# A change to a kernel

A Trainium2 kernel in raw Bass. Each change is traced through the code before it is run; then its result is given, and at the end why.

## The inputs

From the reference program:

~~~python
kernel_name = 'mk_adj_resnorm_d2_adj_r2_888a3c'
~~~

The reference program's inputs, by name, type and shape:

~~~text
x: float32 [32, 256, 256]
adj: bool [32, 256, 256]
L0_gnn_Wq: float32 [256, 256]
L0_gnn_Wk: float32 [256, 256]
L0_gnn_Wv: float32 [256, 256]
L0_gnn_Wo: float32 [256, 256]
L0_gnn_bo: float32 [256]
L1_gnn_gamma: float32 [256]
L1_gnn_beta: float32 [256]
L1_gnn_w_qkv: float32 [1536, 256]
L1_gnn_w_out: float32 [256, 512]
L1_gnn_b_out: float32 [256]
~~~

## The kernel

This version passes the check below.

~~~python
from contextlib import ExitStack
import numpy as np
import concourse.bass as bass
from concourse import mybir
GRAPHS, NODES, DIM = 32, 256, 256
P = 128
CH = NODES // P
HEAD = 64
HEADS = (4, 8)
PAIRS = (2, 4)
SLOTS = PAIRS[0] + PAIRS[1]
INNER = (HEADS[0] * HEAD, HEADS[1] * HEAD)
PROJ = (3, 6)
EPS = 1e-5
SCALE = HEAD ** -0.5
MASKED0 = float(np.finfo(np.float32).max)
MASKED1 = 1e9 / SCALE
LARGEST = 3.0e38
BEFORE = (
    (("xt", 0, 0, 1),),
    (("proj", 0, 0, 1),),
    (("proj", 1, 2, -1),),
    (),
    (("wo", 0, 0, 0),),
    (("wo", 1, 0, -2),),
)
AFTER = (
    (("ht", 1, 0, -1),),
    (("proj", 1, 0, -1), ("proj", 1, 1, -1)),
    (("proj", 1, 3, -1),),
    (("proj", 0, 1, 1),),
    (("proj", 1, 4, -1), ("proj", 1, 5, -1)),
    (("proj", 0, 2, 1),),
)
SLOT = ((0, 0, 0), (0, 0, 1), (1, -2, 3), (1, -1, 0), (1, -1, 1), (1, -1, 2))
def slot_of(k):
    layer, d, pair = SLOT[k % SLOTS]
    return layer, d + k // SLOTS, pair
def bank_users():
    users = []
    for k in range(SLOTS):
        layer, d, pair = slot_of(k - 2)
        users += [*BEFORE[k], ("pv", layer, pair, d), *AFTER[k]]
    return users
USERS = bank_users()
BANKS = 4
ORDER_L1 = ("q", 0), ("k", 0), ("q", 1), ("k", 1), ("v", 0), ("v", 1)
ORDER_L0 = ("q", 0), ("k", 0), ("v", 0)
class Step:
    def __init__(self, t=None, r=None, j=None, first=None):
        self.t, self.r, self.j = t, r, j
        self.first = first
    def has(self, d):
        return self.r is not None or 0 <= self.t + d < GRAPHS
    def parity(self, d):
        return ((self.t if self.r is None else self.j) + d) % 2
    def graph(self, d):
        return self.t + d if self.r is None else self.r * 2 + (self.j + d)
    def count(self, per, d, n):
        if self.r is None:
            return per * (self.t + d) + n
        assert 2 * per * self.first + per * (self.j + d) + n > 0
        return self.r * (2 * per) + (per * (self.j + d) + n)
    def head(self, unit, hh):
        layer, d, pair = unit
        return self.count(HEADS[layer], d, 2 * pair + hh + 1)
    def dma(self, d):
        if self.r is None:
            return 16 * ((self.t + d) // 2 + 1)
        return self.r * 16 + 16 * ((self.j + d) // 2 + 1)
    def hold(self, eng, held):
        if self.r is not None:
            eng.sem_inc(held, 1)
def build(nc, x, adj, wq0, wk0, wv0, wo0, bo0, gamma, beta, wqkv1, wo1, bo1, out):
    f32, f32r, u8 = mybir.dt.float32, mybir.dt.float32r, mybir.dt.uint8
    ALU, ACT = mybir.AluOpType, mybir.ActivationFunctionType
    x_v = x.rearrange("b (c p) e -> b p c e", p=P)
    adj_v = adj.rearrange("b (c p) j -> b p c j", p=P)
    out_v = out.rearrange("b (c p) e -> b p c e", p=P)
    ctx = ExitStack()
    with ctx:
        def sb(name, shape, dt=f32):
            return ctx.enter_context(nc.sbuf_tensor(name, shape, dt))
        def sem(name):
            return ctx.enter_context(nc.semaphore(name))
        W_NAMES = ("q0", "k0", "v0", "o0", "qkv1", "o1")
        SPLIT_AT = {"start": W_NAMES[0:3], (-1, 5): ("o0",), (0, 3): ("qkv1",), (0, 4): ("o1",)}
        W_SHAPE = {"q0": (CH, INNER[0]), "k0": (CH, INNER[0]), "v0": (CH, INNER[0]), "o0": (INNER[0] // P, DIM),
                   "qkv1": (CH, 3 * INNER[1]), "o1": (INNER[1] // P, DIM)}
        W_DRAM = {"q0": wq0, "k0": wk0, "v0": wv0, "o0": wo0, "qkv1": wqkv1, "o1": wo1}
        w_raw = {n: sb(f"w_raw_{n}", [P, *W_SHAPE[n]]) for n in W_NAMES}
        w_hi = {n: sb(f"w_hi_{n}", [P, *W_SHAPE[n]], f32r) for n in W_NAMES}
        w_lo = {n: sb(f"w_lo_{n}", [P, *W_SHAPE[n]], f32r) for n in W_NAMES}
        ident = sb("ident", [P, P])
        minus_half = sb("minus_half", [P, CH])
        gamma_sb = sb("gamma_sb", [P, CH])
        beta_sb = sb("beta_sb", [P, CH])
        bias_sb = [sb(f"bias_sb{n}", [P, DIM]) for n in range(2)]
        x_in = [sb(f"x_in{i}", [P, CH, DIM]) for i in range(2)]
        adj_in = [sb(f"adj_in{i}", [P, CH, NODES], u8) for i in range(2)]
        mask = [[sb(f"mask{n}_{i}", [P, CH, NODES]) for i in range(2)] for n in range(2)]
        xt_hi = [sb(f"xt_hi{n}", [P, CH, NODES], f32r) for n in range(2)]
        xt_lo = [sb(f"xt_lo{n}", [P, CH, NODES], f32r) for n in range(2)]
        ht = sb("ht", [P, CH, NODES])
        qk_hi = [{c: sb(f"{c}_hi{n}", [P, PAIRS[n], NODES], f32r) for c in "qk"} for n in range(2)]
        qk_lo = [{c: sb(f"{c}_lo{n}", [P, PAIRS[n], NODES], f32r) for c in "qk"} for n in range(2)]
        v_hi = [sb(f"v_hi{n}", [P, CH, HEADS[n] * P], f32r) for n in range(2)]
        v_lo = [sb(f"v_lo{n}", [P, CH, HEADS[n] * P], f32r) for n in range(2)]
        ot_hi = [sb(f"ot_hi{n}", [P, PAIRS[n], NODES], f32r) for n in range(2)]
        ot_lo = [sb(f"ot_lo{n}", [P, PAIRS[n], NODES], f32r) for n in range(2)]
        probs = [sb(f"probs{i}", [P, 2, CH, NODES]) for i in range(2)]
        negmax = [sb(f"negmax{i}", [P, 2, CH]) for i in range(2)]
        sums = [sb(f"sums{i}", [P, 2, CH]) for i in range(2)]
        rsums = [sb(f"rsums{i}", [P, 2, CH]) for i in range(2)]
        pt_hi = [sb(f"pt_hi{i}", [P, 2, CH, NODES], f32r) for i in range(2)]
        pt_lo = [sb(f"pt_lo{i}", [P, 2, CH, NODES], f32r) for i in range(2)]
        y = [sb(f"y{n}", [P, CH, DIM]) for n in range(2)]
        x1 = sb("x1", [P, CH, DIM])
        h = sb("h", [P, CH, DIM])
        x1_b = [sb(f"x1_b{i}", [P, CH, DIM]) for i in range(2)]
        out_sb = [sb(f"out_sb{i}", [P, CH, DIM]) for i in range(2)]
        bn = [sb(f"bn{n}", [P, CH, 6]) for n in range(3)]
        stats = [sb(f"stats{n}", [P, CH, 2]) for n in range(3)]
        var_eps = [sb(f"var_eps{n}", [P, CH]) for n in range(3)]
        rstd = [sb(f"rstd{n}", [P, CH]) for n in range(3)]
        ln_in, ln_out = (y[0], x1, y[1]), (x1, h, None)
        banks = [ctx.enter_context(nc.psum_tensor(f"bank{i}", [P, 512], f32)) for i in range(8)]
        s_ps, t_ps, m_ps = banks[0:2], banks[2:4], banks[4:8]
        w_loaded = {n: sem(f"w_loaded_{n}") for n in W_NAMES}
        vec_loaded = sem("vec_loaded")
        x_loaded = [sem(f"x_loaded{i}") for i in range(2)]
        adj_loaded = [sem(f"adj_loaded{i}") for i in range(2)]
        out_stored = [sem(f"out_stored{i}") for i in range(2)]
        w_hi_done = sem("w_hi_done")
        w_lo_done = sem("w_lo_done")
        zeros_done = sem("zeros_done")
        ident_zeroed = sem("ident_zeroed")
        consts_done = sem("consts_done")
        dve_held, pool_held = sem("dve_held"), sem("pool_held")
        def by_layer(name):
            return [sem(f"{name}{n}") for n in range(2)]
        s_done = by_layer("s_done")
        t_done = by_layer("t_done")
        pv_done = by_layer("pv_done")
        proj_done = by_layer("proj_done")
        wo_done = by_layer("wo_done")
        xt_done = by_layer("xt_done")
        max_done = by_layer("max_done")
        rsum_done = by_layer("rsum_done")
        pt_lo_done = by_layer("pt_lo_done")
        ot_lo_done = by_layer("ot_lo_done")
        proj_lo_done = by_layer("proj_lo_done")
        xt_lo_done = by_layer("xt_lo_done")
        exp_done = by_layer("exp_done")
        pt_hi_done = by_layer("pt_hi_done")
        ot_hi_done = by_layer("ot_hi_done")
        proj_hi_done = by_layer("proj_hi_done")
        xt_hi_done = by_layer("xt_hi_done")
        ht_done = sem("ht_done")
        y_done = by_layer("y_done")
        probs_done = by_layer("probs_done")
        mask_sel = sem("mask_sel")
        mask_done = by_layer("mask_done")
        xb_done = by_layer("xb_done")
        bn_done = [sem(f"bn_done{n}") for n in range(3)]
        stats_done = [sem(f"stats_done{n}") for n in range(3)]
        var_done = [sem(f"var_done{n}") for n in range(3)]
        rstd_done = [sem(f"rstd_done{n}") for n in range(3)]
        ln_done = [sem(f"ln_done{n}") for n in range(3)]
        FIRST = 2
        LAST = (GRAPHS - 2) // 2
        def iterations(eng, body):
            for t in range(-1, 2 * FIRST):
                body(Step(t=t))
            with eng.Fori(FIRST, LAST) as r:
                for j in range(2):
                    body(Step(r=r, j=j, first=FIRST))
            for t in range(2 * LAST, GRAPHS + 3):
                body(Step(t=t))
        def before(step, k):
            for k in range(k - 1, k - 1 - 4 * SLOTS, -1):
                layer, d, pair = slot_of(k)
                if step.has(d):
                    return layer, d, pair
            return None
        def last_reader(step, n):
            for back in range(5):
                same = [m for m in range(len(USERS)) if m % BANKS == n % BANKS and (back or m < n)]
                for m in reversed(same):
                    name, layer, which, d = USERS[m]
                    d -= back
                    if step.has(d):
                        return {"pv": (ot_lo_done[layer], step.count(PAIRS[layer], d, which + 1)),
                                "proj": (proj_lo_done[layer], step.count(PROJ[layer], d, which + 1)),
                                "wo": (y_done[layer], step.count(1, d, 1)),
                                "xt": (xt_lo_done[0], step.count(1, d, 1)),
                                "ht": (ht_done, step.count(1, d, 1))}[name]
            return None
        def tasks_of(k):
            n = sum(len(BEFORE[i]) + 1 + len(AFTER[i]) for i in range(k))
            m = n + len(BEFORE[k])
            return ([(n + i, u) for i, u in enumerate(BEFORE[k])], m,
                    [(m + 1 + i, u) for i, u in enumerate(AFTER[k])])
        def v_place(v, layer, at, bank):
            if layer:
                return (v[1][:, at, :].rearrange("p (g d) -> p g d", d=P)[:, :, 0:HEAD],
                        bank[:].rearrange("p (g d) -> p g d", d=HEAD))
            return (v[0][:].rearrange("p c (g d) -> p (c g) d", d=P)[:, :, 0:HEAD],
                    bank[:].rearrange("p (g d) -> p g d", d=HEAD))
        block = ctx.enter_context(nc.Block())
        @block.sync
        def _(sp):
            def body(step):
                if step.has(1):
                    par = step.parity(1)
                    if step.has(-1):
                        sp.wait_ge(y_done[0], step.count(1, -1, 1))
                    sp.dma_start(x_in[par][:], x_v[step.graph(1)]).then_inc(x_loaded[par], 16)
                    if step.has(-1):
                        sp.wait_ge(mask_done[0], step.count(1, -1, 1))
                    if step.has(-1):
                        sp.wait_ge(mask_done[1], step.count(1, -1, 1))
                    sp.dma_start(adj_in[par][:], adj_v[step.graph(1)]).then_inc(adj_loaded[par], 16)
                if step.t == -1:
                    sp.dma_start(gamma_sb[:], gamma.rearrange("(c p) -> p c", p=P), allow_slow_non_contiguous=True).then_inc(vec_loaded, 16)
                    sp.dma_start(beta_sb[:], beta.rearrange("(c p) -> p c", p=P), allow_slow_non_contiguous=True).then_inc(vec_loaded, 16)
                    for b_sb, b in zip(bias_sb, (bo0, bo1)):
                        sp.dma_start(b_sb[:], b.rearrange("(a n) -> a n", a=1).broadcast_to([P, DIM])).then_inc(vec_loaded, 16)
                if step.has(-3):
                    par = step.parity(-3)
                    sp.wait_ge(ln_done[2], step.count(1, -3, 1))
                    sp.dma_start(out_v[step.graph(-3)], out_sb[par][:]).then_inc(out_stored[par], 16)
            iterations(sp, body)
            for s in out_stored:
                sp.wait_ge(s, 16 * GRAPHS // 2)
        @block.tensor
        def _(pe):
            def three(ps, a_hi, a_lo, b_hi, b_lo, start, stop):
                nc.tensor.matmul(ps, a_hi, b_hi, start=start, stop=False)
                nc.tensor.matmul(ps, a_hi, b_lo, start=False, stop=False)
                return nc.tensor.matmul(ps, a_lo, b_hi, start=False, stop=stop)
            def scores(step, k):
                layer, d, pair = slot_of(k)
                if not step.has(d):
                    return
                pe.wait_ge(proj_lo_done[layer], step.count(PROJ[layer], d, 2 if pair < 2 else 4))
                if prev := before(step, k):
                    pe.wait_ge(max_done[prev[0]], step.head(prev, 1))
                q, kk = (qk_hi[layer]["q"], qk_lo[layer]["q"]), (qk_hi[layer]["k"], qk_lo[layer]["k"])
                parts = ((0, 0), (0, 1), (1, 0))
                for ic in range(CH):
                    for n, (a, b) in enumerate(parts):
                        for hh in range(2):
                            rows = slice(hh * HEAD, (hh + 1) * HEAD)
                            mm = nc.tensor.matmul(s_ps[hh][:, ic * NODES:(ic + 1) * NODES],
                                                  q[a][rows, pair, ic * P:(ic + 1) * P], kk[b][rows, pair, :],
                                                  start=n == 0, stop=n == 2)
                            if ic == CH - 1 and n == 2:
                                mm.then_inc(s_done[layer], 1)
            def transposes(step, k):
                layer, d, pair = slot_of(k)
                if not step.has(d):
                    return
                for hh in range(2):
                    pe.wait_ge(probs_done[layer], step.head((layer, d, pair), hh))
                    if prev := before(step, k):
                        pe.wait_ge(pt_lo_done[prev[0]], step.head(prev, hh))
                    for jc in range(CH):
                        for ic in range(CH):
                            o = jc * NODES + ic * P
                            mm = nc.tensor.transpose(t_ps[hh][:, o:o + P], probs[k % 2][:, hh, ic, jc * P:(jc + 1) * P],
                                                     ident[:])
                    mm.then_inc(t_done[layer], 1)
            def attend(step, k, n):
                layer, d, pair = slot_of(k)
                if not step.has(d):
                    return
                pe.wait_ge(pt_lo_done[layer], step.head((layer, d, pair), 1))
                pe.wait_ge(proj_lo_done[layer], step.count(PROJ[layer], d, PROJ[layer]))
                if reader := last_reader(step, n):
                    pe.wait_ge(*reader)
                ps = m_ps[n % BANKS][:, 0:NODES]
                for hh in range(2):
                    o = (2 * pair + hh) * P - hh * HEAD
                    for jc in range(CH):
                        mm = three(ps, v_hi[layer][:, jc, o:o + P], v_lo[layer][:, jc, o:o + P],
                                   pt_hi[k % 2][:, hh, jc, :], pt_lo[k % 2][:, hh, jc, :],
                                   hh == 0 and jc == 0, hh == 1 and jc == CH - 1)
                mm.then_inc(pv_done[layer], 1)
            def project(step, layer, which, d, n):
                what, at = (ORDER_L0, ORDER_L1)[layer][which]
                pe.wait_ge(xt_lo_done[layer], step.count(1, d, 1))
                if step.r is None:
                    pe.wait_ge(w_lo_done, 5 if layer else which + 1)
                if reader := last_reader(step, n):
                    pe.wait_ge(*reader)
                a_hi, a_lo = xt_hi[layer], xt_lo[layer]
                name = "qkv1" if layer else what + "0"
                w_at = "qkv".index(what) * INNER[1] if layer else 0
                bank = m_ps[n % BANKS]
                if what == "v":
                    for jc in (at,) if layer else range(CH):
                        ps = bank[:, 0:INNER[1]] if layer else bank[:, jc * INNER[0]:(jc + 1) * INNER[0]]
                        cols, rows = slice(w_at, w_at + INNER[layer]), slice(jc * P, (jc + 1) * P)
                        for c in range(CH):
                            mm = three(ps, a_hi[:, c, rows], a_lo[:, c, rows], w_hi[name][:, c, cols],
                                       w_lo[name][:, c, cols], c == 0, c == CH - 1)
                else:
                    for i in range(2):
                        ps, o = bank[:, i * NODES:(i + 1) * NODES], w_at + (2 * at + i) * P
                        for c in range(CH):
                            mm = three(ps, w_hi[name][:, c, o:o + P], w_lo[name][:, c, o:o + P],
                                       a_hi[:, c, :], a_lo[:, c, :], c == 0, c == CH - 1)
                mm.then_inc(proj_done[layer], 1)
            def output_product(step, layer, d, n):
                pe.wait_ge(ot_lo_done[layer], step.count(PAIRS[layer], d, PAIRS[layer]))
                if step.r is None:
                    pe.wait_ge(w_lo_done, 6 if layer else 4)
                if reader := last_reader(step, n):
                    pe.wait_ge(*reader)
                name = f"o{layer}"
                for ic in range(CH):
                    ps, rows = m_ps[n % BANKS][:, ic * DIM:(ic + 1) * DIM], slice(ic * P, (ic + 1) * P)
                    for c in range(PAIRS[layer]):
                        mm = three(ps, ot_hi[layer][:, c, rows], ot_lo[layer][:, c, rows],
                                   w_hi[name][:, c, :], w_lo[name][:, c, :], c == 0, c == PAIRS[layer] - 1)
                mm.then_inc(wo_done[layer], 1)
            def transpose_rows(step, layer, d, n):
                if layer:
                    src = h
                    pe.wait_ge(ln_done[1], step.count(1, d, 1))
                else:
                    src = x_in[step.parity(d)]
                    pe.wait_ge(x_loaded[step.parity(d)], step.dma(d))
                if reader := last_reader(step, n):
                    pe.wait_ge(*reader)
                for c in range(CH):
                    for ic in range(CH):
                        o = c * NODES + ic * P
                        mm = nc.tensor.transpose(m_ps[n % BANKS][:, o:o + P], src[:, ic, c * P:(c + 1) * P], ident[:])
                mm.then_inc(xt_done[layer], 1)
            def task(step, n, user):
                name, layer, which, d = user
                if not step.has(d):
                    return
                if name == "proj":
                    project(step, layer, which, d, n)
                elif name == "wo":
                    output_product(step, layer, d, n)
                else:
                    transpose_rows(step, layer, d, n)
            pe.wait_ge(consts_done, 1)
            def body(step):
                for k in range(SLOTS):
                    first, pv, last = tasks_of(k)
                    scores(step, k)
                    for n, user in first:
                        task(step, n, user)
                    transposes(step, k - 1)
                    attend(step, k - 2, pv)
                    for n, user in last:
                        task(step, n, user)
            iterations(pe, body)
        @block.scalar
        def _(act):
            for n in W_NAMES:
                act.dma_start(w_raw[n][:], W_DRAM[n].rearrange("(c p) n -> p c n", p=P)).then_inc(w_loaded[n], 16)
            def split_weight(n):
                act.wait_ge(w_loaded[n], 16)
                nc.scalar.activation(w_hi[n][:], w_raw[n][:], ACT.Copy).then_inc(w_hi_done, 1)
            for n in SPLIT_AT["start"]:
                split_weight(n)
            def exponentials(step, k, hh):
                layer, d, pair = slot_of(k)
                if not step.has(d):
                    return
                act.wait_ge(max_done[layer], step.head((layer, d, pair), hh))
                for ic in range(CH):
                    e = nc.scalar.activation(probs[k % 2][:, hh, ic, :], probs[k % 2][:, hh, ic, :], ACT.Exp,
                                             bias=negmax[k % 2][:, hh, ic:ic + 1], scale=-1.0,
                                             accum_out=sums[k % 2][:, hh, ic:ic + 1])
                e.then_inc(exp_done[layer], 1)
            def transposed_hi(step, k):
                layer, d, pair = slot_of(k)
                if not step.has(d):
                    return
                for hh in range(2):
                    act.wait_ge(t_done[layer], step.head((layer, d, pair), hh))
                    nc.scalar.activation(pt_hi[k % 2][:, hh, :, :], t_ps[hh][:].rearrange("p (c i) -> p c i", c=CH),
                                         ACT.Copy).then_inc(pt_hi_done[layer], 1)
            def attended_hi(step, k, n):
                layer, d, pair = slot_of(k)
                if not step.has(d):
                    return
                act.wait_ge(pv_done[layer], step.count(PAIRS[layer], d, pair + 1))
                nc.scalar.activation(ot_hi[layer][:, pair, :], m_ps[n % BANKS][:, 0:NODES],
                                     ACT.Copy).then_inc(ot_hi_done[layer], 1)
            def task(step, n, user):
                name, layer, which, d = user
                if not step.has(d) or name == "wo":
                    return
                bank = m_ps[n % BANKS]
                if name == "proj":
                    act.wait_ge(proj_done[layer], step.count(PROJ[layer], d, which + 1))
                    what, at = (ORDER_L0, ORDER_L1)[layer][which]
                    if what == "v":
                        if step.r is None:
                            act.wait_ge(zeros_done, layer + 1)
                        dst, src = v_place(v_hi, layer, at, bank)
                    else:
                        dst, src = qk_hi[layer][what][:, 2 * at:2 * at + 2, :], bank[:].rearrange("p (c i) -> p c i", c=2)
                    nc.scalar.activation(dst, src, ACT.Copy).then_inc(proj_hi_done[layer], 1)
                elif name == "xt":
                    act.wait_ge(xt_done[0], step.count(1, d, 1))
                    nc.scalar.activation(xt_hi[0][:], bank[:].rearrange("p (c i) -> p c i", c=CH),
                                         ACT.Copy).then_inc(xt_hi_done[0], 1)
                else:
                    if step.r is None:
                        act.wait_ge(vec_loaded, 64)
                    act.wait_ge(xt_done[1], step.count(1, d, 1))
                    if step.has(d - 1):
                        act.wait_ge(xt_lo_done[1], step.count(1, d - 1, 1))
                    for c in range(CH):
                        a = nc.scalar.activation(ht[:, c, :], bank[:, c * NODES:(c + 1) * NODES], ACT.Identity,
                                                 bias=beta_sb[:, c:c + 1], scale=gamma_sb[:, c:c + 1])
                    a.then_inc(ht_done, 1)
            def body(step):
                for k in range(SLOTS):
                    first, pv, last = tasks_of(k)
                    exponentials(step, k, 0)
                    for n, user in first:
                        task(step, n, user)
                    exponentials(step, k, 1)
                    transposed_hi(step, k - 1)
                    attended_hi(step, k - 2, pv)
                    for n, user in last:
                        task(step, n, user)
                    if step.t is not None:
                        for n in SPLIT_AT.get((step.t, k), ()):
                            split_weight(n)
            iterations(act, body)
        @block.vector
        def _(dve):
            def split_weight(n):
                dve.wait_ge(w_hi_done, W_NAMES.index(n) + 1)
                nc.vector.tensor_tensor(w_lo[n][:], w_raw[n][:], w_hi[n][:].bitcast(f32),
                                        ALU.subtract).then_inc(w_lo_done, 1)
            for n in SPLIT_AT["start"]:
                split_weight(n)
            def maxima(step, k):
                layer, d, pair = slot_of(k)
                if not step.has(d):
                    return
                for hh in range(2):
                    if hh == 0:
                        dve.wait_ge(mask_done[layer], step.count(1, d, 1))
                    dve.wait_ge(s_done[layer], step.head((layer, d, pair), hh))
                    step.hold(dve, dve_held)
                    for ic in range(CH):
                        m = nc.vector.tensor_tensor_reduce(
                            out=probs[k % 2][:, hh, ic, :], in0=s_ps[hh][:, ic * NODES:(ic + 1) * NODES],
                            in1=mask[layer][step.parity(d)][:, ic, :], scale=-SCALE, scalar=LARGEST,
                            op0=ALU.add, op1=ALU.min, accum_out=negmax[k % 2][:, hh, ic:ic + 1])
                    m.then_inc(max_done[layer], 1)
            def reciprocal_sums(step, k, hh):
                layer, d, pair = slot_of(k)
                if not step.has(d):
                    return
                dve.wait_ge(exp_done[layer], step.head((layer, d, pair), hh))
                nc.vector.reciprocal(rsums[k % 2][:, hh, :], sums[k % 2][:, hh, :]).then_inc(rsum_done[layer], 1)
            def transposed_lo(step, k, hh):
                layer, d, pair = slot_of(k)
                if not step.has(d):
                    return
                dve.wait_ge(pt_hi_done[layer], step.head((layer, d, pair), hh))
                nc.vector.tensor_tensor(pt_lo[k % 2][:, hh, :, :], t_ps[hh][:].rearrange("p (c i) -> p c i", c=CH),
                                        pt_hi[k % 2][:, hh, :, :].bitcast(f32), ALU.subtract).then_inc(pt_lo_done[layer], 1)
            def attended_lo(step, k, n):
                layer, d, pair = slot_of(k)
                if not step.has(d):
                    return
                dve.wait_ge(ot_hi_done[layer], step.count(PAIRS[layer], d, pair + 1))
                nc.vector.tensor_tensor(ot_lo[layer][:, pair, :], m_ps[n % BANKS][:, 0:NODES],
                                        ot_hi[layer][:, pair, :].bitcast(f32), ALU.subtract).then_inc(ot_lo_done[layer], 1)
            def statistics(step, w, d):
                for ic in range(CH):
                    b = nc.vector.bn_stats(bn[w][:, ic, :], ln_in[w][:, ic, :])
                b.then_inc(bn_done[w], 1)
                dve.wait_ge(bn_done[w], step.count(1, d, 1))
                step.hold(dve, dve_held)
                for ic in range(CH):
                    b = nc.vector.bn_aggr(stats[w][:, ic, :], bn[w][:, ic, :])
                b.then_inc(stats_done[w], 1)
            def normalise(step, w, d):
                if not step.has(d):
                    return
                dst = ln_out[w] if w < 2 else out_sb[step.parity(d)]
                if w == 0:
                    if step.has(d - 1):
                        dve.wait_ge(xb_done[1], step.count(1, d - 1, 1))
                if w == 1:
                    if step.has(d - 1):
                        dve.wait_ge(xt_done[1], step.count(1, d - 1, 1))
                if w == 2:
                    if step.has(d - 2):
                        dve.wait_ge(out_stored[step.parity(d)], step.dma(d - 2))
                dve.wait_ge(rstd_done[w], step.count(1, d, 1))
                for ic in range(CH):
                    o = nc.vector.tensor_scalar(dst[:, ic, :], ln_in[w][:, ic, :], stats[w][:, ic, 0:1],
                                                rstd[w][:, ic:ic + 1], ALU.subtract, ALU.mult)
                o.then_inc(ln_done[w], 1)
            def task(step, n, user):
                name, layer, which, d = user
                if not step.has(d):
                    return
                bank = m_ps[n % BANKS]
                if name == "proj":
                    dve.wait_ge(proj_hi_done[layer], step.count(PROJ[layer], d, which + 1))
                    what, at = (ORDER_L0, ORDER_L1)[layer][which]
                    if what == "v":
                        (dst, src), (hi, _) = v_place(v_lo, layer, at, bank), v_place(v_hi, layer, at, bank)
                    else:
                        dst, src = qk_lo[layer][what][:, 2 * at:2 * at + 2, :], bank[:].rearrange("p (c i) -> p c i", c=2)
                        hi = qk_hi[layer][what][:, 2 * at:2 * at + 2, :]
                    nc.vector.tensor_tensor(dst, src, hi.bitcast(f32), ALU.subtract).then_inc(proj_lo_done[layer], 1)
                elif name == "xt":
                    dve.wait_ge(xt_hi_done[0], step.count(1, d, 1))
                    nc.vector.tensor_tensor(xt_lo[0][:], bank[:].rearrange("p (c i) -> p c i", c=CH),
                                            xt_hi[0][:].bitcast(f32), ALU.subtract).then_inc(xt_lo_done[0], 1)
                elif name == "ht":
                    dve.wait_ge(ht_done, step.count(1, d, 1))
                    nc.vector.tensor_copy(xt_hi[1][:], ht[:]).then_inc(xt_hi_done[1], 1)
                else:
                    res = x1_b[step.parity(d)] if layer else x_in[step.parity(d)]
                    dve.wait_ge(xb_done[layer], step.count(1, d, 1))
                    dve.wait_ge(wo_done[layer], step.count(1, d, 1))
                    nc.vector.tensor_tensor(y[layer][:], bank[:].rearrange("p (c i) -> p c i", c=CH), res[:],
                                            ALU.add).then_inc(y_done[layer], 1)
                    dve.wait_ge(y_done[layer], step.count(1, d, 1))
                    statistics(step, 2 * layer, d)
            def body(step):
                for k in range(SLOTS):
                    first, pv, last = tasks_of(k)
                    maxima(step, k)
                    if k == 0:
                        normalise(step, 1, -1)
                        normalise(step, 2, -3)
                    if k == 5 and step.has(0):
                        normalise(step, 0, 0)
                        dve.wait_ge(ln_done[0], step.count(1, 0, 1))
                        statistics(step, 1, 0)
                    for n, user in first:
                        task(step, n, user)
                    reciprocal_sums(step, k, 0)
                    reciprocal_sums(step, k, 1)
                    transposed_lo(step, k - 1, 0)
                    transposed_lo(step, k - 1, 1)
                    attended_lo(step, k - 2, pv)
                    for n, user in last:
                        task(step, n, user)
                    if step.t is not None:
                        for n in SPLIT_AT.get((step.t, k), ()):
                            split_weight(n)
            iterations(dve, body)
        @block.gpsimd
        def _(pool):
            nc.gpsimd.memset(minus_half[:], -0.5)
            nc.gpsimd.memset(ident[:], 0.0).then_inc(ident_zeroed, 1)
            pool.wait_ge(ident_zeroed, 1)
            nc.gpsimd.affine_select(out=ident[:], in_=ident[:], compare_op=ALU.not_equal, fill=1.0, base=0,
                                    pattern=[[-1, P]], channel_multiplier=1).then_inc(consts_done, 1)
            pool.wait_ge(consts_done, 1)
            for hi, lo in zip(v_hi, v_lo):
                nc.gpsimd.memset(hi[:].bitcast(f32), 0.0)
                nc.gpsimd.memset(lo[:].bitcast(f32), 0.0).then_inc(zeros_done, 1)
            pool.wait_ge(vec_loaded, 64)
            def probabilities(step, k, hh):
                layer, d, pair = slot_of(k)
                if not step.has(d):
                    return
                pool.wait_ge(rsum_done[layer], step.head((layer, d, pair), hh))
                step.hold(pool, pool_held)
                for ic in range(CH):
                    e = probs[k % 2][:, hh, ic, :]
                    o = nc.gpsimd.tensor_scalar(e, e, rsums[k % 2][:, hh, ic:ic + 1], 1.0, ALU.mult, ALU.mult)
                o.then_inc(probs_done[layer], 1)
            def reciprocal_std(step, w, d):
                if not step.has(d):
                    return
                pool.wait_ge(stats_done[w], step.count(1, d, 1))
                step.hold(pool, pool_held)
                nc.gpsimd.tensor_scalar(var_eps[w][:], stats[w][:, :, 1], EPS, 1.0, ALU.add,
                                        ALU.mult).then_inc(var_done[w], 1)
                pool.wait_ge(var_done[w], step.count(1, d, 1))
                nc.gpsimd.tensor_tensor(rstd[w][:], var_eps[w][:], minus_half[:], ALU.pow).then_inc(rstd_done[w], 1)
            def make_mask(step, layer, d):
                if not step.has(d):
                    return
                m = mask[layer][step.parity(d)]
                pool.wait_ge(adj_loaded[step.parity(d)], step.dma(d))
                if step.has(d - 2):
                    pool.wait_ge(max_done[layer], step.count(HEADS[layer], d - 2, HEADS[layer]))
                step.hold(pool, pool_held)
                o = nc.gpsimd.tensor_scalar(m[:], adj_in[step.parity(d)][:], -1.0, (MASKED0, MASKED1)[layer],
                                            ALU.add, ALU.mult)
                if layer == 0:
                    o.then_inc(mask_done[0], 1)
                    return
                o.then_inc(mask_sel, 1)
                pool.wait_ge(mask_sel, step.count(1, d, 1))
                step.hold(pool, pool_held)
                nc.gpsimd.affine_select(out=m[:], in_=m[:], compare_op=ALU.not_equal, fill=0.0, base=0,
                                        pattern=[[P, CH], [-1, NODES]], channel_multiplier=1).then_inc(mask_done[1], 1)
            def add_bias(step, layer, d):
                if not step.has(d):
                    return
                if layer:
                    src, dst = x1, x1_b[step.parity(d)]
                    pool.wait_ge(ln_done[0], step.count(1, d, 1))
                    if step.has(d - 2):
                        pool.wait_ge(y_done[1], step.count(1, d - 2, 1))
                else:
                    src = dst = x_in[step.parity(d)]
                    pool.wait_ge(xt_done[0], step.count(1, d, 1))
                for ic in range(CH):
                    o = nc.gpsimd.tensor_tensor(dst[:, ic, :], src[:, ic, :], bias_sb[layer][:], ALU.add)
                o.then_inc(xb_done[layer], 1)
            def ht_lo(step, d):
                if not step.has(d):
                    return
                pool.wait_ge(xt_hi_done[1], step.count(1, d, 1))
                nc.gpsimd.tensor_tensor(xt_lo[1][:], ht[:], xt_hi[1][:].bitcast(f32),
                                        ALU.subtract).then_inc(xt_lo_done[1], 1)
            def body(step):
                for k in range(SLOTS):
                    if k == 1:
                        ht_lo(step, -1)
                    if k == 4:
                        reciprocal_std(step, 0, 0)
                    if k == 5:
                        reciprocal_std(step, 1, 0)
                        reciprocal_std(step, 2, -2)
                    probabilities(step, k, 0)
                    probabilities(step, k, 1)
                    if k == 1:
                        make_mask(step, 0, 1)
                    if k == 2:
                        add_bias(step, 0, 0)
                    if k == 3:
                        make_mask(step, 1, 0)
                    if k == 5:
                        add_bias(step, 1, 0)
            iterations(pool, body)
_INS = ["x", "adj", "L0_gnn_Wq", "L0_gnn_Wk", "L0_gnn_Wv", "L0_gnn_Wo", "L0_gnn_bo", "L1_gnn_gamma", "L1_gnn_beta",
        "L1_gnn_w_qkv", "L1_gnn_w_out", "L1_gnn_b_out"]
_TRANSPOSED = ("L1_gnn_w_qkv", "L1_gnn_w_out")
def kernel(**inputs):
    import concourse.bacc as _bacc
    from concourse.bass_utils import run_bass_kernel_spmd as _run
    nc = _bacc.Bacc("TRN2", target_bir_lowering=False, num_devices=1)
    arrays, args = {}, []
    for name in _INS:
        a = np.asarray(inputs[name])
        if name in _TRANSPOSED:
            a = a.T
        a = np.ascontiguousarray(a)
        arrays[f"in_{name}"] = a
        args.append(nc.dram_tensor(f"in_{name}", a.shape, mybir.dt.from_np(a.dtype), kind="ExternalInput").ap())
    out = nc.dram_tensor("out_0", (GRAPHS, NODES, DIM), mybir.dt.float32, kind="ExternalOutput").ap()
    build(nc, *args, out)
    r = _run(nc, [arrays], core_ids=[0])
    return r.results[0]["out_0"]
~~~

## The check

Each version is built for the chip and then run in the instruction-level simulator with its race detector on. The run must end, and the outputs must be finite and agree with the reference within bounds. A version can fail by a data race, a semaphore race, a deadlock, NaN or inf, wrong values, a read of memory that it has not written, or a refusal by the build. The simulator fills memory that was never written with NaN and refuses most reads of bytes that still belong to an earlier tile.

## Change 1, to the kernel above

~~~diff
--- before.py
+++ after.py
@@ -21,7 +21,7 @@
     (("proj", 0, 0, 1),),
     (("proj", 1, 2, -1),),
     (),
-    (("wo", 0, 0, 0),),
+    (),
     (("wo", 1, 0, -2),),
 )
 AFTER = (
@@ -29,7 +29,7 @@
     (("proj", 1, 0, -1), ("proj", 1, 1, -1)),
     (("proj", 1, 3, -1),),
     (("proj", 0, 1, 1),),
-    (("proj", 1, 4, -1), ("proj", 1, 5, -1)),
+    (("wo", 0, 0, 0), ("proj", 1, 4, -1), ("proj", 1, 5, -1)),
     (("proj", 0, 2, 1),),
 )
 SLOT = ((0, 0, 0), (0, 0, 1), (1, -2, 3), (1, -1, 0), (1, -1, 1), (1, -1, 2))
@@ -104,10 +104,11 @@
         ht = sb("ht", [P, CH, NODES])
         qk_hi = [{c: sb(f"{c}_hi{n}", [P, PAIRS[n], NODES], f32r) for c in "qk"} for n in range(2)]
         qk_lo = [{c: sb(f"{c}_lo{n}", [P, PAIRS[n], NODES], f32r) for c in "qk"} for n in range(2)]
-        v_hi = [sb(f"v_hi{n}", [P, CH, HEADS[n] * P], f32r) for n in range(2)]
-        v_lo = [sb(f"v_lo{n}", [P, CH, HEADS[n] * P], f32r) for n in range(2)]
+        v = [sb(f"v{n}", [P, CH, HEADS[n] * P], f32r) for n in range(2)]
         ot_hi = [sb(f"ot_hi{n}", [P, PAIRS[n], NODES], f32r) for n in range(2)]
         ot_lo = [sb(f"ot_lo{n}", [P, PAIRS[n], NODES], f32r) for n in range(2)]
+        half = [sb(f"half{i}", [P, NODES]) for i in range(2)]
+        ot = [sb(f"ot{i}", [P, NODES]) for i in range(2)]
         probs = [sb(f"probs{i}", [P, 2, CH, NODES]) for i in range(2)]
         negmax = [sb(f"negmax{i}", [P, 2, CH]) for i in range(2)]
         sums = [sb(f"sums{i}", [P, 2, CH]) for i in range(2)]
@@ -133,7 +134,6 @@
         out_stored = [sem(f"out_stored{i}") for i in range(2)]
         w_hi_done = sem("w_hi_done")
         w_lo_done = sem("w_lo_done")
-        zeros_done = sem("zeros_done")
         ident_zeroed = sem("ident_zeroed")
         consts_done = sem("consts_done")
         dve_held, pool_held = sem("dve_held"), sem("pool_held")
@@ -148,6 +148,8 @@
         max_done = by_layer("max_done")
         rsum_done = by_layer("rsum_done")
         pt_lo_done = by_layer("pt_lo_done")
+        half_done = by_layer("half_done")
+        ot_done = by_layer("ot_done")
         ot_lo_done = by_layer("ot_lo_done")
         proj_lo_done = by_layer("proj_lo_done")
         xt_lo_done = by_layer("xt_lo_done")
@@ -190,7 +192,7 @@
                     name, layer, which, d = USERS[m]
                     d -= back
                     if step.has(d):
-                        return {"pv": (ot_lo_done[layer], step.count(PAIRS[layer], d, which + 1)),
+                        return {"pv": (ot_done[layer], step.count(PAIRS[layer], d, which + 1)),
                                 "proj": (proj_lo_done[layer], step.count(PROJ[layer], d, which + 1)),
                                 "wo": (y_done[layer], step.count(1, d, 1)),
                                 "xt": (xt_lo_done[0], step.count(1, d, 1)),
@@ -201,12 +203,11 @@
             m = n + len(BEFORE[k])
             return ([(n + i, u) for i, u in enumerate(BEFORE[k])], m,
                     [(m + 1 + i, u) for i, u in enumerate(AFTER[k])])
-        def v_place(v, layer, at, bank):
-            if layer:
-                return (v[1][:, at, :].rearrange("p (g d) -> p g d", d=P)[:, :, 0:HEAD],
-                        bank[:].rearrange("p (g d) -> p g d", d=HEAD))
-            return (v[0][:].rearrange("p c (g d) -> p (c g) d", d=P)[:, :, 0:HEAD],
-                    bank[:].rearrange("p (g d) -> p g d", d=HEAD))
+        def v_place(layer, at, bank, lo):
+            chunks = v[1][:, at, :] if layer else v[0][:].rearrange("p c n -> p (c n)")
+            quarters = chunks.rearrange("p (g f d) -> p g f d", f=4, d=HEAD)
+            return (quarters[:, :, 1:3, :] if lo else quarters[:, :, 0:4:3, :],
+                    bank[:].rearrange("p (g f d) -> p g f d", f=2, d=HEAD))
         block = ctx.enter_context(nc.Block())
         @block.sync
         def _(sp):
@@ -279,13 +280,13 @@
                 pe.wait_ge(proj_lo_done[layer], step.count(PROJ[layer], d, PROJ[layer]))
                 if reader := last_reader(step, n):
                     pe.wait_ge(*reader)
-                ps = m_ps[n % BANKS][:, 0:NODES]
                 for hh in range(2):
-                    o = (2 * pair + hh) * P - hh * HEAD
+                    ps, o = m_ps[n % BANKS][:, hh * NODES:(hh + 1) * NODES], (2 * pair + hh) * P
                     for jc in range(CH):
-                        mm = three(ps, v_hi[layer][:, jc, o:o + P], v_lo[layer][:, jc, o:o + P],
-                                   pt_hi[k % 2][:, hh, jc, :], pt_lo[k % 2][:, hh, jc, :],
-                                   hh == 0 and jc == 0, hh == 1 and jc == CH - 1)
+                        for part in (pt_hi, pt_lo):
+                            mm = nc.tensor.matmul(ps, v[layer][:, jc, o:o + P], part[k % 2][:, hh, jc, :],
+                                                  start=jc == 0 and part is pt_hi,
+                                                  stop=jc == CH - 1 and part is pt_lo)
                 mm.then_inc(pv_done[layer], 1)
             def project(step, layer, which, d, n):
                 what, at = (ORDER_L0, ORDER_L1)[layer][which]
@@ -380,21 +381,29 @@
                                              bias=negmax[k % 2][:, hh, ic:ic + 1], scale=-1.0,
                                              accum_out=sums[k % 2][:, hh, ic:ic + 1])
                 e.then_inc(exp_done[layer], 1)
-            def transposed_hi(step, k):
-                layer, d, pair = slot_of(k)
-                if not step.has(d):
-                    return
+            def transposed_hi(step, k, hh):
+                layer, d, pair = slot_of(k)
+                if not step.has(d):
+                    return
+                act.wait_ge(t_done[layer], step.head((layer, d, pair), hh))
+                nc.scalar.activation(pt_hi[k % 2][:, hh, :, :], t_ps[hh][:].rearrange("p (c i) -> p c i", c=CH),
+                                     ACT.Copy).then_inc(pt_hi_done[layer], 1)
+            def attended_halves(step, k, n):
+                layer, d, pair = slot_of(k)
+                if not step.has(d):
+                    return
+                act.wait_ge(pv_done[layer], step.count(PAIRS[layer], d, pair + 1))
                 for hh in range(2):
-                    act.wait_ge(t_done[layer], step.head((layer, d, pair), hh))
-                    nc.scalar.activation(pt_hi[k % 2][:, hh, :, :], t_ps[hh][:].rearrange("p (c i) -> p c i", c=CH),
-                                         ACT.Copy).then_inc(pt_hi_done[layer], 1)
-            def attended_hi(step, k, n):
-                layer, d, pair = slot_of(k)
-                if not step.has(d):
-                    return
-                act.wait_ge(pv_done[layer], step.count(PAIRS[layer], d, pair + 1))
-                nc.scalar.activation(ot_hi[layer][:, pair, :], m_ps[n % BANKS][:, 0:NODES],
-                                     ACT.Copy).then_inc(ot_hi_done[layer], 1)
+                    rows, other = slice(hh * HEAD, (hh + 1) * HEAD), slice((1 - hh) * HEAD, (2 - hh) * HEAD)
+                    a = nc.scalar.activation(half[k % 2][rows, :], m_ps[n % BANKS][other, hh * NODES:(hh + 1) * NODES],
+                                             ACT.Copy)
+                a.then_inc(half_done[layer], 1)
+            def attended_hi(step, k):
+                layer, d, pair = slot_of(k)
+                if not step.has(d):
+                    return
+                act.wait_ge(ot_done[layer], step.count(PAIRS[layer], d, pair + 1))
+                nc.scalar.activation(ot_hi[layer][:, pair, :], ot[k % 2][:], ACT.Copy).then_inc(ot_hi_done[layer], 1)
             def task(step, n, user):
                 name, layer, which, d = user
                 if not step.has(d) or name == "wo":
@@ -404,9 +413,7 @@
                     act.wait_ge(proj_done[layer], step.count(PROJ[layer], d, which + 1))
                     what, at = (ORDER_L0, ORDER_L1)[layer][which]
                     if what == "v":
-                        if step.r is None:
-                            act.wait_ge(zeros_done, layer + 1)
-                        dst, src = v_place(v_hi, layer, at, bank)
+                        dst, src = v_place(layer, at, bank, False)
                     else:
                         dst, src = qk_hi[layer][what][:, 2 * at:2 * at + 2, :], bank[:].rearrange("p (c i) -> p c i", c=2)
                     nc.scalar.activation(dst, src, ACT.Copy).then_inc(proj_hi_done[layer], 1)
@@ -427,14 +434,24 @@
             def body(step):
                 for k in range(SLOTS):
                     first, pv, last = tasks_of(k)
+                    early = not first
+                    if early:
+                        transposed_hi(step, k - 1, 0)
+                        transposed_hi(step, k - 1, 1)
                     exponentials(step, k, 0)
                     for n, user in first:
                         task(step, n, user)
                     exponentials(step, k, 1)
-                    transposed_hi(step, k - 1)
-                    attended_hi(step, k - 2, pv)
-                    for n, user in last:
+                    if not early:
+                        transposed_hi(step, k - 1, 0)
+                        transposed_hi(step, k - 1, 1)
+                    attended_halves(step, k - 2, pv)
+                    for i, (n, user) in enumerate(last):
                         task(step, n, user)
+                        if i == 0:
+                            attended_hi(step, k - 2)
+                    if not last:
+                        attended_hi(step, k - 2)
                     if step.t is not None:
                         for n in SPLIT_AT.get((step.t, k), ()):
                             split_weight(n)
@@ -475,13 +492,16 @@
                 dve.wait_ge(pt_hi_done[layer], step.head((layer, d, pair), hh))
                 nc.vector.tensor_tensor(pt_lo[k % 2][:, hh, :, :], t_ps[hh][:].rearrange("p (c i) -> p c i", c=CH),
                                         pt_hi[k % 2][:, hh, :, :].bitcast(f32), ALU.subtract).then_inc(pt_lo_done[layer], 1)
-            def attended_lo(step, k, n):
-                layer, d, pair = slot_of(k)
-                if not step.has(d):
-                    return
-                dve.wait_ge(ot_hi_done[layer], step.count(PAIRS[layer], d, pair + 1))
-                nc.vector.tensor_tensor(ot_lo[layer][:, pair, :], m_ps[n % BANKS][:, 0:NODES],
-                                        ot_hi[layer][:, pair, :].bitcast(f32), ALU.subtract).then_inc(ot_lo_done[layer], 1)
+            def attended_sum(step, k, n):
+                layer, d, pair = slot_of(k)
+                if not step.has(d):
+                    return
+                dve.wait_ge(half_done[layer], step.count(PAIRS[layer], d, pair + 1))
+                for hh in range(2):
+                    rows = slice(hh * HEAD, (hh + 1) * HEAD)
+                    o = nc.vector.tensor_tensor(ot[k % 2][rows, :], m_ps[n % BANKS][rows, hh * NODES:(hh + 1) * NODES],
+                                                half[k % 2][rows, :], ALU.add)
+                o.then_inc(ot_done[layer], 1)
             def statistics(step, w, d):
                 for ic in range(CH):
                     b = nc.vector.bn_stats(bn[w][:, ic, :], ln_in[w][:, ic, :])
@@ -518,7 +538,7 @@
                     dve.wait_ge(proj_hi_done[layer], step.count(PROJ[layer], d, which + 1))
                     what, at = (ORDER_L0, ORDER_L1)[layer][which]
                     if what == "v":
-                        (dst, src), (hi, _) = v_place(v_lo, layer, at, bank), v_place(v_hi, layer, at, bank)
+                        (dst, src), (hi, _) = v_place(layer, at, bank, True), v_place(layer, at, bank, False)
                     else:
                         dst, src = qk_lo[layer][what][:, 2 * at:2 * at + 2, :], bank[:].rearrange("p (c i) -> p c i", c=2)
                         hi = qk_hi[layer][what][:, 2 * at:2 * at + 2, :]
@@ -551,11 +571,15 @@
                         statistics(step, 1, 0)
                     for n, user in first:
                         task(step, n, user)
+                    if not first:
+                        transposed_lo(step, k - 1, 0)
+                        transposed_lo(step, k - 1, 1)
                     reciprocal_sums(step, k, 0)
                     reciprocal_sums(step, k, 1)
-                    transposed_lo(step, k - 1, 0)
-                    transposed_lo(step, k - 1, 1)
-                    attended_lo(step, k - 2, pv)
+                    if first:
+                        transposed_lo(step, k - 1, 0)
+                        transposed_lo(step, k - 1, 1)
+                    attended_sum(step, k - 2, pv)
                     for n, user in last:
                         task(step, n, user)
                     if step.t is not None:
@@ -570,9 +594,6 @@
             nc.gpsimd.affine_select(out=ident[:], in_=ident[:], compare_op=ALU.not_equal, fill=1.0, base=0,
                                     pattern=[[-1, P]], channel_multiplier=1).then_inc(consts_done, 1)
             pool.wait_ge(consts_done, 1)
-            for hi, lo in zip(v_hi, v_lo):
-                nc.gpsimd.memset(hi[:].bitcast(f32), 0.0)
-                nc.gpsimd.memset(lo[:].bitcast(f32), 0.0).then_inc(zeros_done, 1)
             pool.wait_ge(vec_loaded, 64)
             def probabilities(step, k, hh):
                 layer, d, pair = slot_of(k)
@@ -631,17 +652,25 @@
                 pool.wait_ge(xt_hi_done[1], step.count(1, d, 1))
                 nc.gpsimd.tensor_tensor(xt_lo[1][:], ht[:], xt_hi[1][:].bitcast(f32),
                                         ALU.subtract).then_inc(xt_lo_done[1], 1)
+            def attended_lo(step, k):
+                layer, d, pair = slot_of(k)
+                if not step.has(d):
+                    return
+                pool.wait_ge(ot_hi_done[layer], step.count(PAIRS[layer], d, pair + 1))
+                nc.gpsimd.tensor_tensor(ot_lo[layer][:, pair, :], ot[k % 2][:], ot_hi[layer][:, pair, :].bitcast(f32),
+                                        ALU.subtract).then_inc(ot_lo_done[layer], 1)
             def body(step):
                 for k in range(SLOTS):
                     if k == 1:
                         ht_lo(step, -1)
-                    if k == 4:
-                        reciprocal_std(step, 0, 0)
                     if k == 5:
                         reciprocal_std(step, 1, 0)
                         reciprocal_std(step, 2, -2)
                     probabilities(step, k, 0)
                     probabilities(step, k, 1)
+                    attended_lo(step, k - 2)
+                    if k == 4:
+                        reciprocal_std(step, 0, 0)
                     if k == 1:
                         make_mask(step, 0, 1)
                     if k == 2:
~~~

### Trace

1. The diff, in order.
   - `BEFORE`/`AFTER`: `("wo", 0, 0, 0)` moves from first of k=4 to the first of `AFTER[4]`, so users 12 and 13 swap and banks 0 and 1 change roles there.
   - `v_hi`, `v_lo` become one `v`; `half` and `ot` (two [P, 256] f32 each) are new.
   - `zeros_done` goes; `half_done` and `ot_done` come in. `last_reader` for "pv" now gives `ot_done`.
   - `v_place`: quarters of 64 columns.
   - `attend`: two column halves of the bank, no zero padding.
   - ACT: `transposed_hi` per head and sometimes early, `attended_halves`, `attended_hi` from `ot`.
   - DVE: `attended_sum` writes `ot`; `transposed_lo` sometimes early.
   - Pool: memsets removed, `attended_lo` new, `reciprocal_std(0,0)` later in k=4.

2. User table: 0 xt, 1 pv, 2 ht, 3 proj, 4 pv, 5-6 proj, 7 proj, 8 pv, 9 proj, 10 pv, 11 proj, 12 pv, 13 wo0, 14-15 proj, 16 wo1, 17 pv, 18 proj. There are still 19. Bank 1 for user 13 was last used by 9, whose reader is `proj_lo_done[1]`; bank 0 for 12 was last used by 8, whose reader is `ot_done`. The `ot_done` increment follows `half_done`, so both the ACT and DVE reads of a pv bank precede its reuse.

3. Does `v` hold a value in every byte that PE reads? With f=4, hi takes quarters 0 and 3, lo takes 1 and 2. For heads 2g and 2g+1 that gives [hi, lo] and [lo, hi]. Layer 1: 1024 columns, g=4, bank 4·2·64=512. Layer 0: 2·512 columns, the same. All quarters are written before `proj_lo_done` reaches `PROJ[layer]`, which `attend` awaits, so the lost memset leaves no gap. The patterns have three free dims at most, within the Trainium skill's three 3-D patterns for the two-input Vector form.

4. Values. Head hh=0 has hi in rows 0-63 and lo in 64-127; hh=1 the reverse. `half[rows]` copies `m_ps[other]`, and `attended_sum` adds `m_ps[rows]`. Their sum is (v_hi+v_lo)(pt_hi+pt_lo), for each head. The hh=1 start comes after group hh=0 is finished; the Trainium skill's PSUM page says that `first_mm` clears bits and not data, so the first half keeps its sums. The add has one PSUM and one SBUF input, starting at the same partition. The copy starts at 64 or 0 on both sides.

5. Deadlock with the moved wo0? It needs `ot_lo_done[0]` of slots 0 and 1, made by Pool at k=2 and k=3. Pool k=3 waits `probabilities(3)`, then ACT `ot_hi`, which waits `ot_done`, all from iteration 3. At k=4 Pool passes `attended_lo(2)` and then waits `stats_done[0]`, from DVE's wo0 task in the same k. DVE k=5 `normalise(0)` waits that Pool result. ACT's `attended_hi` comes after `half_done` and needs only DVE's earlier `attended_sum`. No circle closes.

6. Early transposes at k=3 and k=4: `transposed_hi(k-1)` waits `t_done`, from `probs_done(k-1)`, made by Pool in iteration k-1. Nothing there depends on exponentials of k. This closes.

7. Reuse of `half[k%2]`: ACT writes it for slot k after `pv_done(k)`, which needs `pt_lo_done(k)` from DVE in iteration k+1, after `attended_sum(k-2)` in iteration k. Ordered for every existing slot.

8. Reuse of `ot[k%2]`: two readers, ACT `attended_hi(k-2)` and Pool `attended_lo(k-2)`, both in iteration k. DVE writes it again in iteration k+2, after `dve.wait_ge(half_done...)`. The ACT read is before ACT's own `half_done(k)`. Is the Pool read covered? Pool's order in iteration k is:
   `probabilities(step, k, 0)`, `probabilities(step, k, 1)`, `attended_lo(step, k - 2)`.
   So `probs_done(k)`, behind `pv_done(k)`, comes before the read and proves nothing about it.

9. In a middle trip another chain exists. In iteration k+2 DVE does `transposed_lo(k+1)` before `attended_sum(k)`; it rests on `pt_hi_done(k+1)`, `t_done(k+1)`, `probs_done(k+1)`, which Pool issues in iteration k+1 behind `attended_lo(k-2)`. Ordered, provided that slot k+1 exists.

10. Where does slot k+1 not exist? Number slots globally as 6t+k. At t=31 slots 186-191 exist. At t=32, slots 192 and 193 are layer 0 of graph 32, absent; 194-197 exist. So slot 191 (layer 1, graph 30, pair 2) has no successor. Its buffer is `ot[1]`, last used by slot 189 (pair 0, k=3). Pool `attended_lo(189)` runs at t=31, k=5, after `probabilities(191)`. DVE `attended_sum(191)` runs at t=32, k=1, where `transposed_lo(192)` returns at `if not step.has(d)`.

11. Any other order? Pool increments at or after that read, before the write at t=32, k=1: `ot_lo_done[1]` (189, 190), `xb_done[1]` for graph 31, `xt_lo_done[1]` for graph 31.
    - `ot_lo_done[1]` is awaited only in `output_product`; the next is wo1 of graph 30 at t=32, k=5, later. wo1 of graph 29 at t=31 needs only slot 188.
    - `xb_done[1]` of 31: `normalise(0, 0)` at t=32 is absent; the wo1 task for it is at t=33.
    - `xt_lo_done[1]` of 31: PE's projections 5 and 6 follow `attend(191)`; ACT's ht task asks only for graph 30.
    - `normalise(1,-1)` at t=32 waits `rstd_done[1]` of 31, which Pool issued at k=5 ahead of `probabilities(191)`.
    - `attend(191)` takes its bank reader for user 4: user 0 is absent, then user 16 a step back, `y_done[1]` of graph 29. That came earlier.
    Nothing orders the read before the write.

12. The same happens at t=33: slots 198 and 199 are absent, so `attended_sum(197)` writes `ot[1]` with `attended_lo(195)` unordered. The prologue is safe: slot 7 lacks successor 8, but the last user of `ot[1]` was slot 1, whose Pool read precedes `probabilities(7)`.

13. Remaining: `ot_hi` and `ot_lo` rewrites follow PE's wo through `pv_done`. Pool's `attended_lo` touches SBUF only. SBUF use falls by 12 KiB of v and grows by 4 KiB.

14. Weighing: shapes, values and progress hold. The one fault is the write-after-read on `ot[1]` between Pool and DVE at the tail, where absent layer 0 slots remove the chain. The timing gap there is wide, so only a detector that follows semaphore order, rather than observed times, would report it. Forecast: a data race.

Verdict before the run: it fails with a data race (chance of passing: 24 in 100).

### Result

The version failed with a data race.

~~~text
RaceCondition: Single-core race (core 0)
WRITE(ot1) without proper synchronization with prior op READ(ot1) which is Pool instruction #1382, but this WRITE is only synchronized with Pool instructions through #1381.
Prior Instruction I-6716 :  PL TensorTensor wait:S[ot_hi_done1]>=121 out=[dt.float32r@ot_lo1_set:[[1024, 128], [1, 256]]] in=[dt.float32@ot1_set:[[256, 128], [1, 256]], dt.float32@ot_hi1_set:[[1024, 128], [1, 256]]] op=AluOpType.subtract  update:S[ot_lo_done1]++1
Current Instruction I-5898 : DVE TensorTensor wait:S[half_done1]>=123 out=[dt.float32@ot1_set:[[256, 64], [1, 256]]] in=[dt.float32@bank4_set:[[512, 64], [1, 256]], dt.float32@half1_set:[[256, 64], [1, 256]]] op=AluOpType.add 
~~~

## Trying a fix

Steps 8 to 11 found this fault. The prior READ(ot1), I-6716 with `ot_hi_done1` >= 121, is Pool's slot 189: graph 30, pair 0, 4·30+1. The WRITE(ot1), I-5898 with `half_done1` >= 123, is DVE's slot 191, pair 2. The repair must make `attended_sum` wait for `ot_lo_done` of the buffer's previous existing slot.

~~~diff
--- before.py
+++ after.py
@@ -497,4 +497,9 @@
                 if not step.has(d):
                     return
+                for prev in range(k - 2, k - 8, -2):
+                    p_layer, p_d, p_pair = slot_of(prev)
+                    if step.has(p_d):
+                        dve.wait_ge(ot_lo_done[p_layer], step.count(PAIRS[p_layer], p_d, p_pair + 1))
+                        break
                 dve.wait_ge(half_done[layer], step.count(PAIRS[layer], d, pair + 1))
                 for hh in range(2):
~~~

Slot 191 now waits for `ot_lo_done[1]` >= 121, the increment of the named read; slot 197 waits for slot 195. Absent slots are skipped, and six slots back reach slot 0 from slot 6. The awaited Pool work belongs to iteration k, while DVE waits in iteration k+2, so no circle should close. In the loop the lowest `d` is -3, and the count assertion holds. No buffer or semaphore is added. A second hidden race is the remaining risk. Chance of passing: 88 in 100.

The patched version passed the check.

The named pair no longer races, and no second fault showed in the simulator; the patched version was not run on a chip. The patch cures the fault: the write now requires the Pool read's own increment. In middle trips that order already held, so the wait adds no order there, and all of change 1 stays. The same loop covers `attended_sum(197)`, which no run tested alone.

## Why change 1 failed

The deciding rule, from the code and the Trainium skill's overview, is that independent engines are ordered only by semaphores. Before the change there was no `ot` buffer: DVE itself made `ot_lo` from the bank, and Pool read nothing on this path. On a chip the hazard is real, but a long chain of PE, ACT and DVE work runs from `probabilities(191)`, the Pool work just before the read, to the write; whether the race would strike was not run.

The trace in hindsight. The forecast was right, by the right cause. Steps 8 to 11 decided it: step 9 found the indirect chain, step 10 the slots where it breaks, step 11 tried the other Pool signals.

Step 12's second place, `attended_sum(197)` against `attended_lo(195)`, was not reported by a run of its own. The patched version covers it with `ot_lo_done[1]` at 4·31+1 = 125. Step 14's remark on the wide timing gap is an estimate. The patched version, which changes none of the layout and keeps every order that steps 2 to 7 relied on, supports those closures in the simulator.

To carry over. When a change gives a double buffer a second reader on another engine, check that the next write is ordered after that reader's read, by its own wait or through a chain of waits. If the order comes only through a neighbouring slot's work, retrace it at the first and last trips, where that slot may not exist.
